# Causal mask added on the Vector engine in the row-maximum step of the attention scores

A Trainium2 kernel in raw Bass, reviewed for correctness before it was run.

## The reference

~~~python
import numpy as np
import jax
import jax.numpy as jnp
def _softmax(x, axis=-1):
    return jax.nn.softmax(x, axis=axis)
def _gelu(x):
    return jax.nn.gelu(x, approximate=True)
def _silu(x):
    return jax.nn.silu(x)
def _sigmoid(x):
    return jax.nn.sigmoid(x)
def _layernorm(x, axis=-1, eps=1e-05):
    m = jnp.mean(x, axis=axis, keepdims=True)
    v = jnp.var(x, axis=axis, keepdims=True)
    return (x - m) / jnp.sqrt(v + eps)
def _scatter_add(tgt, idx, src, axis=0):
    return tgt.at[idx].add(src)
def _segment_sum(src, seg, n):
    return jax.ops.segment_sum(src, seg, n)
kernel_name = 'mk_recurrent_d1_jaxref_r8_885042'
def setup_inputs(seed: int=0):
    np.random.seed(seed)
    _w = jnp.asarray
    def _L0_attn_setup():
        import jax, jax.numpy as jnp
        import numpy as np
        NUM_HEADS = 16
        NUM_UNITS = 128
        NEG = -2.0 ** 32 + 1.0
        EPS = 1e-08
        def _attention(x, Wq, bq, Wk, bk, Wv, bv, gamma, beta):
            B, T, C = x.shape
            H = NUM_HEADS
            U = NUM_UNITS
            dh = U // H
            Q = jax.nn.relu(x @ Wq + bq)
            K = jax.nn.relu(x @ Wk + bk)
            V = jax.nn.relu(x @ Wv + bv)
            Qh = Q.reshape(B, T, H, dh)
            Kh = K.reshape(B, T, H, dh)
            Vh = V.reshape(B, T, H, dh)
            scores = jnp.einsum('bqhd,bkhd->bhqk', Qh, Kh) / np.sqrt(dh)
            key_mask = jnp.sign(jnp.abs(jnp.sum(x, axis=-1)))
            scores = jnp.where(key_mask[:, None, None, :] == 0, NEG, scores)
            tril = jnp.tril(jnp.ones((T, T), dtype=scores.dtype))
            scores = jnp.where(tril[None, None, :, :] == 0, NEG, scores)
            attn = jax.nn.softmax(scores, axis=-1)
            query_mask = jnp.sign(jnp.abs(jnp.sum(x, axis=-1)))
            attn = attn * query_mask[:, None, :, None]
            out = jnp.einsum('bhqk,bkhd->bqhd', attn, Vh).reshape(B, T, U)
            out = out + x
            mean = jnp.mean(out, axis=-1, keepdims=True)
            var = jnp.mean((out - mean) ** 2, axis=-1, keepdims=True)
            normalized = (out - mean) / jnp.sqrt(var + EPS)
            return gamma * normalized + beta
        key = jax.random.key(seed)
        ks = jax.random.split(key, 8)
        B, T, C = (2, 256, 128)
        U = NUM_UNITS
        x = jax.random.normal(ks[0], (B, T, C), dtype=jnp.float32)
        s = 1.0 / np.sqrt(C)
        Wq = jax.random.normal(ks[1], (C, U), dtype=jnp.float32) * s
        Wk = jax.random.normal(ks[2], (C, U), dtype=jnp.float32) * s
        Wv = jax.random.normal(ks[3], (C, U), dtype=jnp.float32) * s
        bq = jnp.zeros((U,), dtype=jnp.float32)
        bk = jnp.zeros((U,), dtype=jnp.float32)
        bv = jnp.zeros((U,), dtype=jnp.float32)
        gamma = jnp.ones((U,), dtype=jnp.float32)
        beta = jnp.zeros((U,), dtype=jnp.float32)
        return {'x': x, 'Wq': Wq, 'bq': bq, 'Wk': Wk, 'bk': bk, 'Wv': Wv, 'bv': bv, 'gamma': gamma, 'beta': beta}
    _L0_attn_in = _L0_attn_setup()
    def _L0_ffn_setup():
        import jax, jax.numpy as jnp
        import numpy as np
        MICRO_BATCHES = 2
        TOP_K = 2
        NUM_EXPERTS = 8
        B, S, D = (4, 512, 128)
        H = 4 * D
        key = jax.random.key(seed)
        ks = jax.random.split(key, 8)
        s = 0.02
        return {'x': jax.random.normal(ks[0], (B, S, D), jnp.float32), 'ln_scale': jnp.ones((D,), jnp.float32), 'ln_bias': jnp.zeros((D,), jnp.float32), 'attn_w': jax.random.normal(ks[1], (D, D), jnp.float32) * s, 'attn_b': jnp.zeros((D,), jnp.float32), 'gate_w': jax.random.normal(ks[2], (NUM_EXPERTS, D), jnp.float32) * s, 'w1': jax.random.normal(ks[3], (NUM_EXPERTS, D, H), jnp.float32) * s, 'b1': jnp.zeros((NUM_EXPERTS, H), jnp.float32), 'w2': jax.random.normal(ks[4], (NUM_EXPERTS, H, D), jnp.float32) * s, 'b2': jnp.zeros((NUM_EXPERTS, D), jnp.float32), 'next_w': jax.random.normal(ks[5], (D, D), jnp.float32) * s, 'next_b': jnp.zeros((D,), jnp.float32)}
    _L0_ffn_in = _L0_ffn_setup()
    _d = {'L0_attn_x': _L0_attn_in['x'], 'L0_attn_Wq': _L0_attn_in['Wq'], 'L0_attn_bq': _L0_attn_in['bq'], 'L0_attn_Wk': _L0_attn_in['Wk'], 'L0_attn_bk': _L0_attn_in['bk'], 'L0_attn_Wv': _L0_attn_in['Wv'], 'L0_attn_bv': _L0_attn_in['bv'], 'L0_attn_gamma': _L0_attn_in['gamma'], 'L0_attn_beta': _L0_attn_in['beta'], 'L0_ffn_ln_scale': _L0_ffn_in['ln_scale'], 'L0_ffn_ln_bias': _L0_ffn_in['ln_bias'], 'L0_ffn_attn_w': _L0_ffn_in['attn_w'], 'L0_ffn_attn_b': _L0_ffn_in['attn_b'], 'L0_ffn_gate_w': _L0_ffn_in['gate_w'], 'L0_ffn_w1': _L0_ffn_in['w1'], 'L0_ffn_b1': _L0_ffn_in['b1'], 'L0_ffn_w2': _L0_ffn_in['w2'], 'L0_ffn_b2': _L0_ffn_in['b2'], 'L0_ffn_next_w': _L0_ffn_in['next_w'], 'L0_ffn_next_b': _L0_ffn_in['next_b']}
    _x0 = _d['L0_attn_x']
    _d['L0_attn_x'] = jax.random.normal(jax.random.fold_in(jax.random.key(seed), 1), (8, 512, 128), dtype=_x0.dtype)
    del _x0
    return _d
def reference(L0_attn_x, L0_attn_Wq, L0_attn_bq, L0_attn_Wk, L0_attn_bk, L0_attn_Wv, L0_attn_bv, L0_attn_gamma, L0_attn_beta, L0_ffn_ln_scale, L0_ffn_ln_bias, L0_ffn_attn_w, L0_ffn_attn_b, L0_ffn_gate_w, L0_ffn_w1, L0_ffn_b1, L0_ffn_w2, L0_ffn_b2, L0_ffn_next_w, L0_ffn_next_b):
    def _L0_attn_ref(x, Wq, bq, Wk, bk, Wv, bv, gamma, beta):
        import jax, jax.numpy as jnp
        import numpy as np
        NUM_HEADS = 16
        NUM_UNITS = 128
        NEG = -2.0 ** 32 + 1.0
        EPS = 1e-08
        def _attention(x, Wq, bq, Wk, bk, Wv, bv, gamma, beta):
            B, T, C = x.shape
            H = NUM_HEADS
            U = NUM_UNITS
            dh = U // H
            Q = jax.nn.relu(x @ Wq + bq)
            K = jax.nn.relu(x @ Wk + bk)
            V = jax.nn.relu(x @ Wv + bv)
            Qh = Q.reshape(B, T, H, dh)
            Kh = K.reshape(B, T, H, dh)
            Vh = V.reshape(B, T, H, dh)
            scores = jnp.einsum('bqhd,bkhd->bhqk', Qh, Kh) / np.sqrt(dh)
            key_mask = jnp.sign(jnp.abs(jnp.sum(x, axis=-1)))
            scores = jnp.where(key_mask[:, None, None, :] == 0, NEG, scores)
            tril = jnp.tril(jnp.ones((T, T), dtype=scores.dtype))
            scores = jnp.where(tril[None, None, :, :] == 0, NEG, scores)
            attn = jax.nn.softmax(scores, axis=-1)
            query_mask = jnp.sign(jnp.abs(jnp.sum(x, axis=-1)))
            attn = attn * query_mask[:, None, :, None]
            out = jnp.einsum('bhqk,bkhd->bqhd', attn, Vh).reshape(B, T, U)
            out = out + x
            mean = jnp.mean(out, axis=-1, keepdims=True)
            var = jnp.mean((out - mean) ** 2, axis=-1, keepdims=True)
            normalized = (out - mean) / jnp.sqrt(var + EPS)
            return gamma * normalized + beta
        return _attention(x, Wq, bq, Wk, bk, Wv, bv, gamma, beta)
    def _L0_ffn_ref(x, ln_scale, ln_bias, attn_w, attn_b, gate_w, w1, b1, w2, b2, next_w, next_b):
        import jax, jax.numpy as jnp
        import numpy as np
        MICRO_BATCHES = 2
        TOP_K = 2
        NUM_EXPERTS = 8
        B, S, D = (4, 512, 128)
        H = 4 * D
        b, s, d = x.shape
        flat = x.reshape(b * s, d)
        mu = jnp.mean(flat, axis=-1, keepdims=True)
        var = jnp.mean((flat - mu) ** 2, axis=-1, keepdims=True)
        xn = (flat - mu) * jax.lax.rsqrt(var + 1e-05) * ln_scale + ln_bias
        x_attn = xn @ attn_w.T + attn_b + flat
        logits = x_attn @ gate_w.T
        _vals, _idx = jax.lax.top_k(logits, TOP_K)
        e = w1.shape[0]
        n = b * s // (MICRO_BATCHES * e)
        xe = x_attn.reshape(MICRO_BATCHES, e, n, d)
        h = jax.nn.gelu(jnp.einsum('mend,edh->menh', xe, w1) + b1[None, :, None, :], approximate=False)
        eo = jnp.einsum('menh,ehd->mend', h, w2) + b2[None, :, None, :]
        eo = eo.reshape(b * s, d)
        out = jax.nn.gelu(eo @ next_w.T + next_b, approximate=False)
        return out.reshape(b, s, d)
    x = L0_attn_x
    xn = _layernorm(x, axis=-1)
    s = _L0_attn_ref(xn, L0_attn_Wq, L0_attn_bq, L0_attn_Wk, L0_attn_bk, L0_attn_Wv, L0_attn_bv, L0_attn_gamma, L0_attn_beta)
    g = _silu(_L0_ffn_ref(xn, L0_ffn_ln_scale, L0_ffn_ln_bias, L0_ffn_attn_w, L0_ffn_attn_b, L0_ffn_gate_w, L0_ffn_w1, L0_ffn_b1, L0_ffn_w2, L0_ffn_b2, L0_ffn_next_w, L0_ffn_next_b))
    x = x + s * g
    return x
_drawn_inputs = setup_inputs
def setup_inputs(seed=0):
    import zlib
    import numpy as np
    out = dict(_drawn_inputs(seed))
    spreads = {'L0_attn_bq': (0.0, 0.8),
     'L0_attn_bk': (0.0, 0.8),
     'L0_attn_bv': (0.0, 0.8),
     'L0_attn_gamma': (1.0, 0.6),
     'L0_attn_beta': (0.0, 0.8),
     'L0_ffn_ln_scale': (1.0, 0.6),
     'L0_ffn_ln_bias': (0.0, 0.8),
     'L0_ffn_attn_b': (0.0, 0.8),
     'L0_ffn_b1': (0.0, 0.8),
     'L0_ffn_b2': (0.0, 0.8),
     'L0_ffn_next_b': (0.0, 0.8)}
    factors = {'L0_attn_Wq': 8.0,
     'L0_attn_Wk': 8.0,
     'L0_attn_Wv': 8.0,
     'L0_ffn_attn_w': 8.0,
     'L0_ffn_w1': 8.0,
     'L0_ffn_w2': 8.0,
     'L0_ffn_next_w': 7.827}
    for name, (base, spread) in spreads.items():
        noise = np.random.default_rng([zlib.crc32(name.encode()), seed]).standard_normal(out[name].shape)
        drawn = base * np.exp(spread * noise) if base else spread * noise
        out[name] = jnp.asarray(drawn.astype(out[name].dtype))
    for name, factor in factors.items():
        out[name] = (out[name] * factor).astype(out[name].dtype)
    return out
~~~

## The kernel before

This version passed the check below.

Parts that the change does not touch are left out, as marked.

~~~python
from contextlib import ExitStack
import concourse.bass as bass
from concourse import mybir
F32 = mybir.dt.float32
BF16 = mybir.dt.bfloat16
I32 = mybir.dt.int32
ALU = mybir.AluOpType
ACT = mybir.ActivationFunctionType
AX = mybir.AxisListType
P = 128
B, T, C = 8, 512, 128
HEADS, DH = 16, 8
E, HID = 8, 512
MB = 2
NT = B * T // P
TB = T // P
STEPS = B // MB
MT = NT // MB
GROUPS = ((0, 2 * TB), (2 * TB, NT - 2 * TB))
EC = T // 2
HC = HID // P
G = 4
NG = HEADS // G
PARTS = 3
VW = DH + 1
SPLIT = PARTS * PARTS * DH
MROW = SPLIT
COPIES = (PARTS, 2 * PARTS - 1)
BIG = 2.0 ** 100
SCALE = float(DH) ** -0.5
RSQRT_SEED = 0x5F3759DF
# ... lines 32 to 44 left out
def rsqrt_newton(link, dve, y, t, a, steps):
    link(dve.tensor_scalar(t.bitcast(I32), a.bitcast(I32), 1, None, ALU.logical_shift_right))
    link(dve.tensor_scalar(y.bitcast(I32), t.bitcast(I32), -1, RSQRT_SEED, ALU.mult, ALU.add))
    for _ in range(steps):
        link(dve.tensor_tensor(t, y, y, ALU.mult))
        link(dve.tensor_tensor(t, t, a, ALU.mult))
        link(dve.tensor_scalar(t, t, -0.5, 1.5, ALU.mult, ALU.add))
        link(dve.tensor_tensor(y, y, t, ALU.mult))
def row_sum(link, dve, total, s16, s8, s4, s2, src):
    add = dve.tensor_tensor
    link(dve.tensor_reduce(s16, src.rearrange("p n (k l) -> p n l k", l=16), AX.X, ALU.add))
    v = s16.rearrange("p n (a b l) -> p n a b l", a=2, b=2)
    link(add(s8, v[:, :, :, 0, :], v[:, :, :, 1, :], ALU.add))
    link(add(s4, s8[:, :, 0, :], s8[:, :, 1, :], ALU.add))
    v = s4.rearrange("p n (a b) -> p n a b", b=2)
    link(add(s2, v[:, :, :, 0], v[:, :, :, 1], ALU.add))
    link(add(total, s2[:, :, 0], s2[:, :, 1], ALU.add))
def build(nc, x, wq, wk, wv, wattn, wnext, w1, w2, cols, rows, out):
    with ExitStack() as ctx:
        build_program(nc, ctx, x, wq, wk, wv, wattn, wnext, w1, w2, cols, rows, out)
def build_program(nc, ctx, x, wq, wk, wv, wattn, wnext, w1, w2, cols, rows, out):
    def sb(name, shape, dt=F32, where=ctx):
        return where.enter_context(nc.sbuf_tensor(name, shape, dt))
    def sem(name):
        return ctx.enter_context(nc.semaphore(name))
    x_tiles = x.rearrange("b (n p) c -> p (b n) c", p=P)
    out_tiles = out.rearrange("b (n p) c -> p (b n) c", p=P)
    q_dram = nc.dram_tensor("q_scratch", (B, PARTS, DH, HEADS, T), BF16, kind="Internal").ap()
    k_dram = nc.dram_tensor("k_scratch", (B, 2 * PARTS - 1, DH, HEADS, T), BF16, kind="Internal").ap()
    mask_dram = nc.dram_tensor("mask_scratch", (NT, P), BF16, kind="Internal").ap()
    x_all = sb("x_all", [P, NT, C])
    xn_all = sb("xn_all", [P, NT, C])
    gate_all = sb("gate_all", [P, NT, C])
    v_all = sb("v_all", [P, NT, HEADS * VW])
    zero_all = sb("zero_all", [P, NT])
    live_all = sb("live_all", [P, NT])
    ones_b = sb("ones_b", [PARTS, T], BF16)
    ident = sb("ident", [P, P])
    ident_b = sb("ident_b", [P, P], BF16)
    causal = sb("causal", [P, P], BF16)
    causalT = sb("causalT", [P, P], BF16)
    rows_sb = sb("rows_sb", [P, 4, C])
    STACK = MROW + 1 + PARTS
    UNIT_DMAS = 16 * (2 * PARTS + 1)
    w1_room, w2_room = sb("w1_room", [P, E * HID]), sb("w2_room", [P, E * HC * C])
    assert NG * G * T == 2 * E * HID == 2 * E * HC * C
    w1_sb = w1_room[:, :].rearrange("p (e h) -> p e h", e=E)
    w2_sb = w2_room[:, :].rearrange("p (e j d) -> p e j d", e=E, j=HC)
    def stack_of(room):
        return room[:, :].bitcast(BF16).rearrange("p (g h t) -> p g h t", g=NG, h=G)
    qx, kx = [stack_of(w1_room)], [stack_of(w2_room)]
    stack_in = [[sem(f"stack_in{par}_{g}") for g in range(NG)] for par in range(2)]
    ones_in = [sem("ones_in_even"), sem("ones_in_odd")]
    banks = ctx.enter_context(nc.psum_tensor("banks", [P, 8, 512], F32))
    def load_queries(sp, b, par, g):
        src = q_dram[bass.ds(b, 1), :, :, G * g:G * g + G, :].rearrange("b p d h t -> (b p d) (h t)")
        for r in range(PARTS):
            sp.dma_start(qx[par][PARTS * DH * r:PARTS * DH * (r + 1), g].rearrange("p h t -> p (h t)"),
                         src).then_inc(stack_in[par][g], 16)
    def load_keys(sp, b, par, g):
        for r in range(PARTS):
            src = k_dram[bass.ds(b, 1), r:r + PARTS, :, G * g:G * g + G, :].rearrange("b p d h t -> (b p d) (h t)")
            sp.dma_start(kx[par][PARTS * DH * r:PARTS * DH * (r + 1), g].rearrange("p h t -> p (h t)"),
                         src).then_inc(stack_in[par][g], 16)
    def load_mask(sp, b, par, g):
        src = mask_dram[bass.ds(b * TB, TB), :].rearrange("n t -> (n t)")
        sp.dma_start(kx[par][MROW:MROW + 1, g],
                     src.unsqueeze(0).unsqueeze(0).broadcast_to([1, G, T])).then_inc(stack_in[par][g], 16)
    def load_ones(sp, par):
        sp.dma_start(qx[par][MROW:MROW + 1].rearrange("p g h t -> p (g h) t"),
                     ones_b[0:1, :].unsqueeze(1).broadcast_to([1, HEADS, T])).then_inc(ones_in[par], 16)
        sp.dma_start(kx[par][MROW + 1:STACK].rearrange("p g h t -> p (g h) t"),
                     ones_b[:, :].unsqueeze(1).broadcast_to([PARTS, HEADS, T])).then_inc(ones_in[par], 16)
    with ExitStack() as one:
        def s1(name, shape, dt=F32):
            return sb(name, shape, dt, one)
        wq_sb, wk_sb, wv_sb = s1("wq_sb", [P, C]), s1("wk_sb", [P, C]), s1("wv_sb", [P, C])
        wattn_sb, wnext_sb = s1("wattn_sb", [P, C]), s1("wnext_sb", [P, C])
        cols_sb = s1("cols_sb", [P, cols.shape[1]])
        bq, bk, ln_scale, ln_bias, attn_b = (cols_sb[:, k:k + 1] for k in range(5))
        b2 = [cols_sb[:, 5 + e:6 + e] for e in range(E)]
        b1 = [[cols_sb[:, 5 + E + HC * e + j:6 + E + HC * e + j] for j in range(HC)] for e in range(E)]
# ... lines 127 to 154 left out
        TRX, TRL, QB, KB, VB, XB, H0B = range(7)
        x_in = [sem(f"x_in{k}") for k in range(len(GROUPS))]
        rows_in, bias_ready = sem("rows_in"), sem("bias_ready")
        pool_self = sem("pool_self")
        w_in, w_ffn_in = sem("w_in"), sem("w_ffn_in")
        blank, consts = sem("blank"), sem("consts")
        dve_self, act_self = sem("dve_self"), sem("act_self")
        xn_ready, sums_ready = sem("xn_ready"), sem("sums_ready")
# ... lines 163 to 179 left out
        with nc.Block() as block:
# ... lines 181 to 184 left out
                    if k == 0:
                        sp.dma_start(rows_sb[:, :, :],
                                     rows.unsqueeze(0).broadcast_to([P, 4, C])).then_inc(rows_in, 16)
                    if k == 1:
                        for dst, src in ((wq_sb, wq), (wk_sb, wk), (wattn_sb, wattn), (wv_sb, wv), (wnext_sb, wnext)):
                            sp.dma_start(dst[:, :], src).then_inc(w_in, 16)
                        sp.dma_start(cols_sb[:, :], cols).then_inc(w_in, 16)
                sp.dma_start(w1_sb, w1.rearrange("e d h -> d e h")).then_inc(w_ffn_in, 16)
                sp.dma_start(w2_sb.rearrange("p e j d -> p (e j) d"),
                             w2.rearrange("e (j p) d -> p (e j) d", p=P)).then_inc(w_ffn_in, 16)
                with sp.Fori(0, MB) as m:
                    tok = Tokens(sp)
                    for n in range(STEPS):
                        sp.wait_ge(keep_ready, tok.next(keep_ready))
                        sp.dma_start(xn_all[:, bass.ds(m * MT + TB * n, TB), :], xn_st[:, n]).then_inc(xn_kept[n], 16)
                        for o in range(2):
                            sp.wait_ge(low_ready, tok.next(low_ready))
                            for k in range(COPIES[o]):
                                dst = (q_dram, k_dram)[o][bass.ds(m * STEPS + n, 1), k].rearrange("b d h t -> (b h) d t")
                                sp.dma_start(dst, parts[:, o, k % PARTS, :]).then_inc(parts_out[o], 16)
                    tok.settle()
                sp.wait_ge(w1_done, MB * STEPS)
                load_queries(sp, 0, 0, 0)
                load_queries(sp, 0, 0, 1)
                sp.wait_ge(w2_done, MB * STEPS)
                load_keys(sp, 0, 0, 0)
                load_ones(sp, 0)
                load_keys(sp, 0, 0, 1)
                sp.wait_ge(mask_out, 16)
                load_mask(sp, 0, 0, 0)
                load_mask(sp, 0, 0, 1)
            @block.gpsimd
            def _(pool):
                pool.memset(ident[:, :], 0.0).then_inc(blank, 1)
                pool.memset(ident_b[:, :], 0.0).then_inc(blank, 1)
                pool.memset(causal[:, :], 0.0).then_inc(blank, 1)
                pool.memset(causalT[:, :], 0.0).then_inc(blank, 1)
                pool.memset(ones_p[:, :], 1.0).then_inc(blank, 1)
                pool.memset(ones_b[:, :], 1.0).then_inc(blank, 1)
                pool.memset(bias_rows[:, :, :], 0.0).then_inc(blank, 1)
                pool.wait_ge(blank, 7)
                for t in (ident, ident_b):
                    pool.affine_select(out=t[:, :], in_=t[:, :], compare_op=ALU.not_equal, fill=1.0, base=0,
                                       pattern=[[-1, P]], channel_multiplier=1).then_inc(blank, 1)
                pool.affine_select(out=causal[:, :], in_=causal[:, :], compare_op=ALU.is_ge, fill=-BIG, base=0,
                                   pattern=[[-1, P]], channel_multiplier=1).then_inc(blank, 1)
                pool.affine_select(out=causalT[:, :], in_=causalT[:, :], compare_op=ALU.is_ge, fill=-BIG, base=0,
                                   pattern=[[1, P]], channel_multiplier=-1).then_inc(blank, 1)
                pool.memset(v_all[:, :, :], 1.0).then_inc(blank, 1)
                pool.wait_ge(blank, 12)
                pool.sem_inc(consts, 2)
                pool.sem_inc(gate_done, 1)
                chain = [0]
                def link(ins):
                    chain[0] += 1
                    ins.then_inc(pool_self, 1)
                    pool.wait_ge(pool_self, chain[0])
                pool.wait_ge(rows_in, 16)
                both = rows_sb[:, 0:2, :]
                link(pool.tensor_copy(bias_part[:, 0], both))
                link(pool.tensor_tensor(bias_rest[:, :, :], both, bias_part[:, 0], ALU.subtract))
                link(pool.tensor_copy(bias_part[:, 1], bias_rest[:, :, :]))
                link(pool.tensor_tensor(bias_part[:, 2], bias_rest[:, :, :], bias_part[:, 1], ALU.subtract))
                for p in range(PARTS):
                    on_p = slice(32 * p, 32 * p + 1)
                    link(pool.tensor_copy(bias_rows[on_p, :, :], bias_part[on_p, p]))
                pool.sem_inc(bias_ready, 1)
                pool.sem_inc(blank, -12)
            @block.vector
            def _(dve):
                chain = [0]
                def link(ins):
                    chain[0] += 1
                    ins.then_inc(dve_self, 1)
                    dve.wait_ge(dve_self, chain[0])
                tt = dve.tensor_tensor
                def variances(group):
                    t0, n = group
                    at = slice(t0, t0 + n)
                    xg = x_all[:, at, :]
                    row_sum(link, dve, mean[:, at], s16[:, at, :], s8[:, at, :, :], s4[:, at, :], s2[:, at, :], xg)
                    link(dve.tensor_scalar(mean[:, at], mean[:, at], 1.0 / C, None, ALU.mult))
                    link(tt(cen[:, at, :], xg, mean[:, at].unsqueeze(2).broadcast_to([P, n, C]), ALU.subtract))
                    link(tt(work[:, at, :], cen[:, at, :], cen[:, at, :], ALU.mult))
                    link(dve.tensor_reduce(win[:, at, :], work[:, at, :].rearrange("p n (w k) -> p n w k", k=32),
                                           AX.X, ALU.add))
                    link(tt(var[:, at], win[:, at, 0], win[:, at, 1], ALU.add))
                    link(tt(var[:, at], var[:, at], win[:, at, 2], ALU.add))
                    link(tt(var[:, at], var[:, at], win[:, at, 3], ALU.add))
                    link(dve.tensor_scalar(a[:, at], var[:, at], 1.0 / C, 1e-5, ALU.mult, ALU.add))
                def roots(group):
                    at = slice(group[0], group[0] + group[1])
                    a_, y_, t_, s_, sh_, sl_, r_, nr_, rem_ = (v[:, at] for v in (a, y, t, s, sh, sl, r, nr, rem))
                    rsqrt_newton(link, dve, y_, t_, a_, 3)
                    link(tt(s_, a_, y_, ALU.mult))
                    link(dve.tensor_scalar(sh_.bitcast(I32), s_.bitcast(I32), TOP12, None, ALU.bitwise_and))
                    link(tt(sl_, s_, sh_, ALU.subtract))
                    link(tt(t_, sh_, sh_, ALU.mult))
                    link(tt(rem_, a_, t_, ALU.subtract))
                    link(tt(t_, sh_, sl_, ALU.mult))
                    link(dve.scalar_tensor_tensor(out=rem_, in0=t_, scalar=-2.0, in1=rem_, op0=ALU.mult, op1=ALU.add))
                    link(tt(t_, sl_, sl_, ALU.mult))
                    link(tt(rem_, rem_, t_, ALU.subtract))
                    link(tt(t_, rem_, y_, ALU.mult))
                    link(dve.scalar_tensor_tensor(out=s_, in0=t_, scalar=0.5, in1=s_, op0=ALU.mult, op1=ALU.add))
                    link(dve.tensor_scalar(sh_.bitcast(I32), s_.bitcast(I32), TOP12, None, ALU.bitwise_and))
                    link(tt(sl_, s_, sh_, ALU.subtract))
                    link(dve.reciprocal(r_, s_))
                    link(dve.tensor_scalar(nr_, r_, -1.0, None, ALU.mult))
                def quotients(m, n):
# ... lines 295 to 302 left out
                    for in0, by, in1, op, dst in (
                            (qhi, sh, cu, ALU.subtract, wu), (qlo, sh, wu, ALU.add, wu),
                            (qhi, sl, wu, ALU.add, wu), (qlo, sl, wu, ALU.add, wu),
                            (wu, nr, quo, ALU.add, xn_st[:, n])):
                        for k in range(TB):
                            at = m * MT + TB * n + k
# ... lines 309 to 313 left out
                def second_roots(group):
# ... lines 315 to 317 left out
                    link(tt(v2[:, at], v2[:, at], r[:, at], ALU.mult))
                    link(dve.tensor_scalar(v2[:, at], v2[:, at], 1e-5, None, ALU.add))
                    rsqrt_newton(link, dve, y2[:, at], t[:, at], v2[:, at], 3)
                def sums(m, n):
# ... lines 322 to 339 left out
                def gate(tok, i):
                    dve.wait_ge(tah_ready, tok.next(tah_ready))
                    link(dve.scalar_tensor_tensor(out=gate_all[:, TB * i:TB * i + TB, :].rearrange("p n c -> p (n c)"),
                                                  in0=tah[:, :], scalar=1.0, in1=gel[:, :],
                                                  op0=ALU.add, op1=ALU.mult))
                    dve.sem_inc(gate_done, 1)
                tok = Tokens(dve)
# ... lines 347 to 368 left out
                dve.sem_inc(sums_ready, 1)
                link(dve.tensor_scalar(live_all[:, :], zero_all[:, :], -1.0, 1.0, ALU.mult, ALU.add))
                dve.tensor_scalar(mask_b[:, :], zero_all[:, :], -BIG, None, ALU.mult).then_inc(mask_ready, 1)
                rests(tok)
                gate(tok, MB * STEPS - 2)
# ... lines 374 to 377 left out
            def _(act):
# ... lines 379 to 413 left out
                with act.Fori(0, MB) as m:
                    tok = Tokens(act)
                    for n in range(STEPS):
# ... lines 417 to 427 left out
                        for h in range(2):
                            bank = H0B if h == 0 else QB
                            for j in range(HC):
                                if j % 2 == 0:
# ... lines 432 to 454 left out
            def _(pe):
# ... lines 456 to 477 left out
                with pe.Fori(0, MB) as m:
# ... lines 479 to 489 left out
                    for n in range(STEPS):
# ... lines 491 to 504 left out
                        for h in range(2):
                            bank = H0B if h == 0 else QB
                            if h == 1:
                                pe.wait_ge(vb_free, tok.next(vb_free))
                            for j in range(HC):
                                ins = mm(banks[:, bank + j // 2, EC * (j % 2):EC * (j % 2) + EC],
                                         w1_sb[:, 2 * n + h, P * j:P * j + P], xaT[:, EC * h:EC * h + EC],
                                         start=True, stop=True)
                                if h == 0 and j == 0:
                                    ins.then_inc(norm_free, 1)
                                if j % 2 == 1:
                                    ins.then_inc(h_done, 1)
                        for h in range(2):
                            pe.wait_ge(hid_ready, tok.next(hid_ready))
                            for j in range(HC):
                                ins = mm(banks[:, XB, EC * h:EC * h + EC], w2_sb[:, 2 * n + h, j, :],
                                         hid[:, h, j, :], start=(j == 0), stop=(j == HC - 1))
                                if h == 0 and j == 0:
                                    ins.then_inc(w1_done, 1)
                        ins.then_inc(eo_done, 1)
                        second_normed(tok, (n + 1) % STEPS)
                        normed(tok, (n + 1) % STEPS)
                        next_product()
                        attn_product(tok, n + 1)
                    tok.settle()
                pe.wait_ge(mask_ready, 1)
                pe.transpose(banks[:, TRX, :].bitcast(BF16)[0:NT, 0:P], mask_b[:, :],
                             ident_b[:, :]).then_inc(maskT_done, 1)
    with ExitStack() as two:
        def s2b(name, shape, dt=F32):
            return sb(name, shape, dt, two)
        SCHUNKS = ([(3, (h,)) for h in range(G)] + [(2, (h,)) for h in range(G)]
                   + [(1, (0, 1)), (1, (2, 3)), (0, (0, 1)), (0, (2, 3))])
        KCHUNKS = [(TB - 1 - q, heads) for q, heads in SCHUNKS]
        NCH, RING = len(SCHUNKS), 3
        assert NCH % RING == 0
        PT0 = [sum(G * (T - P * i) for i in range(k)) for k in range(TB + 1)]
        vg = s2b("vg", [P, NG, TB, G * VW])
        pt = s2b("pt", [P, PT0[TB]])
        mx = s2b("mx", [P, 2, G, TB])
        mneg = s2b("mneg", [P, 2, G * TB])
        mparts = s2b("mparts", [P, 2, P], BF16)
        mT = s2b("mT", [PARTS * G * TB, 2, P], BF16)
        ots = s2b("ots", [P, T])
        rec = s2b("rec", [P, TB, G])
        att = s2b("att", [P, TB, C])
        res = s2b("res", [P, TB, C])
        seed = s2b("seed", [P, 2, TB])
        newton = s2b("newton", [P, TB])
        mix = s2b("mix", [P, 2, TB, C])
        mixed = s2b("mixed", [P, TB, C])
        half = s2b("half", [P, 2, C])
        stats = s2b("stats2", [P, TB, 6])
        aggr = s2b("aggr2", [P, TB, 2])
        bits = s2b("bits", [P, TB])
        for name, stacks in (("q_odd", qx), ("k_odd", kx)):
            stacks.append(stack_of(s2b(name, [P, E * HID])))
        S0, ST0, OT, MISC = 0, RING, 2 * RING, 2 * RING + 1
        mrow_in = [sem("mrow_in0"), sem("mrow_in1")]
        s_done, s_free = sem("s_done"), sem("s_free")
        mparts_ready, mt_done, mT_ready, misc_free = (sem(n) for n in (
            "mparts_ready", "mt_done", "mT_ready", "misc_free"))
        st_done, exp_done, p_free = sem("st_done"), sem("exp_done"), sem("p_free")
        ot_done, ots_ready, otr_done = sem("ot_done"), sem("ots_ready"), sem("otr_done")
        dve_self, act_self, pool_self = sem("dve_self2"), sem("act_self2"), sem("pool_self2")
        mx_ready, stats_ready, res_free, out_ready, out_stored, out_free = (sem(n) for n in (
            "mx_ready", "stats_ready", "res_free", "out_ready", "out_stored", "out_free"))
        factors_ready, half_out = sem("factors_ready"), sem("half_out")
        with nc.Block() as block:
            @block.sync
            def _(sp):
                def maxima(tok, par, g):
                    sp.wait_ge(mT_ready, tok.next(mT_ready))
                    sp.dma_start(qx[par][MROW + 1:STACK, g].rearrange("p h (n t) -> p (h n) t", t=P),
                                 mT[:, g % 2, :]).then_inc(mrow_in[g % 2], 16)
                def load(b, par, g):
                    load_queries(sp, b, par, g)
                    load_keys(sp, b, par, g)
                    load_mask(sp, b, par, g)
                def batch(tok, b):
                    par, first, last = b % 2, b == 0, b == B - 1
                    for g in range(NG):
                        if g < NG - 1:
                            maxima(tok, par, g + 1)
                        elif not last:
# ... lines 590 to 615 left out
            def _(pool):
# ... lines 617 to 623 left out
                def maxima(tok, u):
                    pool.wait_ge(mx_ready, tok.next(mx_ready))
                    part = [mparts[:, u % 2, G * TB * p:G * TB * (p + 1)] for p in range(PARTS)]
                    link(pool.tensor_scalar(mneg[:, 0], mx[:, u % 2].rearrange("p h n -> p (h n)"), -1.0, None, ALU.mult))
                    link(pool.tensor_copy(part[0], mneg[:, 0]))
                    link(tt(mneg[:, 1], mneg[:, 0], part[0], ALU.subtract))
# ... lines 630 to 633 left out
                def normalise(tok):
                    var, y = seed[:, 0], seed[:, 1]
                    pool.wait_ge(stats_ready, tok.next(stats_ready))
                    for _ in range(3):
                        link(tt(newton[:, :], y, y, ALU.mult))
                        link(tt(newton[:, :], newton[:, :], var, ALU.mult))
                        link(pool.tensor_scalar(newton[:, :], newton[:, :], -0.5, 1.5, ALU.mult, ALU.add))
                        link(tt(y, y, newton[:, :], ALU.mult))
                    link(tt(mix[:, 0], res[:, :, :], aggr[:, :, 0:1].broadcast_to([P, TB, C]), ALU.subtract))
                    link(tt(mix[:, 1], mix[:, 0], y.unsqueeze(2).broadcast_to([P, TB, C]), ALU.mult))
                    pool.sem_inc(res_free, 1)
                def mix_out(tok, b):
                    at = bass.ds(b * TB, TB)
                    link(tt(mix[:, 0], mix[:, 1], half[:, 0:1, :].broadcast_to([P, TB, C]), ALU.mult))
                    link(tt(mix[:, 1], mix[:, 0], half[:, 1:2, :].broadcast_to([P, TB, C]), ALU.add))
                    link(tt(mix[:, 0], mix[:, 1], gate_all[:, at, :], ALU.mult))
                    pool.wait_ge(out_free, tok.next(out_free))
                    tt(mixed[:, :, :], mix[:, 0], x_all[:, at, :], ALU.add).then_inc(out_ready, 1)
                def last_factors(tok, b):
                    at = bass.ds(b * TB, TB)
                    link(tt(mix[:, 1], gate_all[:, at, :], half[:, 1:2, :].broadcast_to([P, TB, C]), ALU.mult))
                    link(tt(mix[:, 1], mix[:, 1], x_all[:, at, :], ALU.add))
                    pool.wait_ge(out_free, tok.next(out_free))
                    link(tt(mix[:, 0], gate_all[:, at, :], half[:, 0:1, :].broadcast_to([P, TB, C]), ALU.mult))
                    pool.sem_inc(factors_ready, 1)
                def batch(tok, b):
                    first, last = b == 0, b == B - 1
                    for g in range(NG):
                        if not (last and g >= NG - 2):
                            maxima(tok, g + 2)
                        if g == 0 and not first:
                            values_in(b, NG - 1)
                        if g > 0 and not last:
                            values_in(b + 1, g - 1)
                        if g == 1 and not first:
                            normalise(tok)
                        if g == 2 and not first:
                            mix_out(tok, b - 1)
                    if last:
                        last_factors(tok, b)
                for g in range(NG):
                    values_in(0, g)
                link(pool.memset(mparts[:, :, :], 0.0))
                tok = Tokens(pool)
                for u in range(2):
                    maxima(tok, u)
                for b in range(B):
                    batch(tok, b)
            @block.vector
            def _(dve):
                chain = [0]
                def link(ins):
                    chain[0] += 1
                    ins.then_inc(dve_self, 1)
                    dve.wait_ge(dve_self, chain[0])
                tt = dve.tensor_tensor
                def chunk(tok, u, c):
                    q, heads = SCHUNKS[c]
                    w = P * (q + 1)
                    dve.wait_ge(s_done, tok.next(s_done))
                    ins = dve.tensor_reduce(mx[:, u % 2, heads[0]:heads[-1] + 1, q],
                                            banks[:, S0 + c % RING, 0:w * len(heads)].rearrange(
                                                "p (h k) -> p h k", k=w), AX.X, ALU.max)
                    if c + 1 < len(SCHUNKS):
                        ins.then_inc(s_free, 1)
                    else:
                        link(ins)
                        dve.sem_inc(s_free, 1)
                        dve.sem_inc(mx_ready, 1)
                def attended(tok, b, g):
                    dve.wait_ge(otr_done, tok.next(otr_done))
                    v = banks[:, MISC, :].rearrange("p (n j w) -> p n j w", n=TB, j=G)
                    link(dve.reciprocal(rec[:, :, :], v[:, :, :, DH]))
                    live = live_all[:, bass.ds(b * TB, TB)].unsqueeze(2).broadcast_to([P, TB, G])
                    link(tt(rec[:, :, :], rec[:, :, :], live, ALU.mult))
                    link(tt(att[:, :, G * DH * g:G * DH * (g + 1)].rearrange("p n (j d) -> p n j d", d=DH),
                            v[:, :, :, 0:DH], rec[:, :, :].unsqueeze(3).broadcast_to([P, TB, G, DH]), ALU.mult))
                    dve.sem_inc(misc_free, 1)
                def last_rows():
                    link(dve.tensor_scalar(seed[:, 0], aggr[:, :, 1], 1e-8, None, ALU.add))
                    rsqrt_newton(link, dve, seed[:, 1], bits[:, :], seed[:, 0], 3)
                    dve.wait_ge(factors_ready, 1)
                    for k in range(0, TB, 2):
                        two = slice(k, k + 2)
                        for i in (k, k + 1):
                            ins = dve.tensor_scalar(res[:, i, :], res[:, i, :], aggr[:, i, 0:1], seed[:, 1, i:i + 1],
                                                    ALU.subtract, ALU.mult)
                        link(ins)
                        link(tt(res[:, two, :], res[:, two, :], mix[:, 0, two, :], ALU.mult))
                        tt(mixed[:, two, :], res[:, two, :], mix[:, 1, two, :], ALU.add).then_inc(half_out, 1)
                def batch_stats(tok, b, piece):
                    if piece == 0:
                        dve.wait_ge(res_free, tok.next(res_free))
                        link(tt(res[:, :, :], att[:, :, :], xn_all[:, bass.ds(b * TB, TB), :], ALU.add))
                    if piece == 1:
                        for k in range(TB):
                            ins = dve.bn_stats(stats[:, k, :], res[:, k, :])
                        link(ins)
                    if piece == 2:
                        for k in range(TB):
                            ins = dve.bn_aggr(aggr[:, k, :], stats[:, k, :])
                        link(ins)
                    if piece == 3:
                        link(dve.tensor_scalar(seed[:, 0], aggr[:, :, 1], 1e-8, None, ALU.add))
                        rsqrt_newton(link, dve, seed[:, 1], bits[:, :], seed[:, 0], 0)
                        dve.sem_inc(stats_ready, 1)
# ... lines 740 to 759 left out
                link(dve.memset(banks[:, OT, :], 0.0))
                dve.sem_inc(s_free, RING)
                dve.sem_inc(res_free, 1)
                dve.sem_inc(misc_free, 1)
# ... lines 764 to 770 left out
            def _(act):
# ... lines 772 to 784 left out
                def batch(tok, b):
                    first, last = b == 0, b == B - 1
                    for g in range(NG):
                        for j, (k, heads) in enumerate(KCHUNKS):
                            act.wait_ge(st_done, tok.next(st_done))
                            if heads[0] == 0 and k < TB - 1:
                                act.wait_ge(p_free, tok.next(p_free))
                            act.activation(weights(k, heads[0], len(heads)),
                                           banks[:, ST0 + j % RING, 0:(T - P * k) * len(heads)],
                                           ACT.Exp, scale=SCALE).then_inc(exp_done, 1)
                            if j == 3 and not (first and g == 0):
# ... lines 796 to 798 left out
                    if last:
                        output(tok)
                act.sem_inc(exp_done, RING)
                act.sem_inc(p_free, 3)
                tok = Tokens(act)
# ... lines 804 to 807 left out
            def _(pe):
                mm = pe.matmul
                def chunk(tok, par, u, c):
                    q, heads = SCHUNKS[c]
                    g, w = u % NG, P * (q + 1)
                    by = par if u < NG else 1 - par
                    pe.wait_ge(s_free, tok.next(s_free))
                    for i, h in enumerate(heads):
                        o = banks[:, S0 + c % RING, w * i:w * i + w]
                        mm(o, qx[by][0:MROW + 1, g, h, P * q:P * q + P], kx[by][0:MROW + 1, g, h, 0:w],
                           start=True, stop=False)
# ... lines 819 to 825 left out
                def keys(tok, par, g, j):
                    k, heads = KCHUNKS[j]
                    n = T - P * k
                    pe.wait_ge(exp_done, tok.next(exp_done))
                    for i, h in enumerate(heads):
                        o = banks[:, ST0 + j % RING, n * i:n * i + n]
                        mm(o, kx[par][0:STACK, g, h, P * k:P * k + P], qx[par][0:STACK, g, h, P * k:T],
                           start=True, stop=False)
                        ins = mm(o[:, 0:P], ident_b[:, :], causalT[:, :], start=False, stop=True)
                    ins.then_inc(st_done, 1)
                def values(g, k):
                    n = T - P * k
                    for h in range(G):
                        ins = mm(banks[32 * h:32 * h + VW, OT, P * k:T], vg[:, g, k, VW * h:VW * h + VW],
                                 pt[:, PT0[k] + h * n:PT0[k] + h * n + n], start=(k == 0), stop=(k == TB - 1),
                                 skip_group_check=True)
                    ins.then_inc(ot_done if k == TB - 1 else p_free, 1)
                def outputs(tok):
                    pe.wait_ge(ots_ready, tok.next(ots_ready))
# ... lines 845 to 848 left out
                def batch(tok, b):
                    par, first, last = b % 2, b == 0, b == B - 1
                    for g in range(NG):
# ... lines 852 to 855 left out
                        for j in range(NCH):
# ... lines 857 to 860 left out
                            if j == 10:
                                values(g, 0)
                                values(g, 1)
                            for c in ((), (0,), (1,), (2, 3))[j] if j < 4 else (j,):
                                if not ahead:
                                    break
                                if first and (g, c) == (2, 0):
                                    pe.wait_ge(ones_in[1], 32)
                                if c == 0:
                                    loaded = stack_in[par if g + 2 < NG else 1 - par][(g + 2) % NG]
                                    pe.wait_ge(loaded, tok.next(loaded, UNIT_DMAS))
                                chunk(tok, par, g + 2, c)
# ... lines 873 to 876 left out
                    if last:
                        pe.wait_ge(exp_done, tok.next(exp_done, RING))
                        values(NG - 1, TB - 2)
                        values(NG - 1, TB - 1)
# ... lines 881 to 891 left out
_COLS = ["L0_attn_bq", "L0_attn_bk", "L0_ffn_ln_scale", "L0_ffn_ln_bias", "L0_ffn_attn_b"]
_ROWS = ["L0_attn_bv", "L0_ffn_next_b", "L0_attn_gamma", "L0_attn_beta"]
def kernel(**inputs):
# ... lines 895 to 909 left out
    for name, v in arrays.items():
        v = np.ascontiguousarray(v)
        maps[f"in_{name}_dram"] = v
        args.append(nc.dram_tensor(f"in_{name}_dram", v.shape, mybir.dt.from_np(v.dtype), kind="ExternalInput").ap())
    args.append(nc.dram_tensor("out_0_dram", (B, T, C), F32, kind="ExternalOutput").ap())
# ... lines 915 to 918 left out
~~~

## The change

The row maximum of each one-head score chunk now comes from one fused Vector instruction. It adds a causal bar to the scores in PSUM and reduces by maximum straight into `mx`. A constant tile `bars` holds zeros followed by the triangular bar, so that its last `w` columns line up with any chunk of width `w`. A scratch tile `barred` takes the elementwise result, which nothing reads, while the two-head chunks keep the plain reduction.

~~~diff
--- before.py
+++ after.py
@@ -82,8 +82,9 @@
     ident = sb("ident", [P, P])
     ident_b = sb("ident_b", [P, P], BF16)
     causal = sb("causal", [P, P], BF16)
     causalT = sb("causalT", [P, P], BF16)
+    bars = sb("bars", [P, T], BF16)
     rows_sb = sb("rows_sb", [P, 4, C])
     STACK = MROW + 1 + PARTS
     UNIT_DMAS = 16 * (2 * PARTS + 1)
     w1_room, w2_room = sb("w1_room", [P, E * HID]), sb("w2_room", [P, E * HC * C])
@@ -221,18 +222,21 @@
                 pool.memset(causalT[:, :], 0.0).then_inc(blank, 1)
                 pool.memset(ones_p[:, :], 1.0).then_inc(blank, 1)
                 pool.memset(ones_b[:, :], 1.0).then_inc(blank, 1)
                 pool.memset(bias_rows[:, :, :], 0.0).then_inc(blank, 1)
-                pool.wait_ge(blank, 7)
+                pool.memset(bars[:, :], 0.0).then_inc(blank, 1)
+                pool.wait_ge(blank, 8)
                 for t in (ident, ident_b):
                     pool.affine_select(out=t[:, :], in_=t[:, :], compare_op=ALU.not_equal, fill=1.0, base=0,
                                        pattern=[[-1, P]], channel_multiplier=1).then_inc(blank, 1)
                 pool.affine_select(out=causal[:, :], in_=causal[:, :], compare_op=ALU.is_ge, fill=-BIG, base=0,
                                    pattern=[[-1, P]], channel_multiplier=1).then_inc(blank, 1)
+                pool.affine_select(out=bars[:, T - P:T], in_=bars[:, T - P:T], compare_op=ALU.is_ge, fill=-BIG, base=0,
+                                   pattern=[[-1, P]], channel_multiplier=1).then_inc(blank, 1)
                 pool.affine_select(out=causalT[:, :], in_=causalT[:, :], compare_op=ALU.is_ge, fill=-BIG, base=0,
                                    pattern=[[1, P]], channel_multiplier=-1).then_inc(blank, 1)
                 pool.memset(v_all[:, :, :], 1.0).then_inc(blank, 1)
-                pool.wait_ge(blank, 12)
+                pool.wait_ge(blank, 14)
                 pool.sem_inc(consts, 2)
                 pool.sem_inc(gate_done, 1)
                 chain = [0]
                 def link(ins):
@@ -248,9 +252,9 @@
                 for p in range(PARTS):
                     on_p = slice(32 * p, 32 * p + 1)
                     link(pool.tensor_copy(bias_rows[on_p, :, :], bias_part[on_p, p]))
                 pool.sem_inc(bias_ready, 1)
-                pool.sem_inc(blank, -12)
+                pool.sem_inc(blank, -14)
             @block.vector
             def _(dve):
                 chain = [0]
                 def link(ins):
@@ -545,8 +549,9 @@
         mneg = s2b("mneg", [P, 2, G * TB])
         mparts = s2b("mparts", [P, 2, P], BF16)
         mT = s2b("mT", [PARTS * G * TB, 2, P], BF16)
         ots = s2b("ots", [P, T])
+        barred = s2b("barred", [P, T], BF16)
         rec = s2b("rec", [P, TB, G])
         att = s2b("att", [P, TB, C])
         res = s2b("res", [P, TB, C])
         seed = s2b("seed", [P, 2, TB])
@@ -690,11 +695,16 @@
                 def chunk(tok, u, c):
                     q, heads = SCHUNKS[c]
                     w = P * (q + 1)
                     dve.wait_ge(s_done, tok.next(s_done))
-                    ins = dve.tensor_reduce(mx[:, u % 2, heads[0]:heads[-1] + 1, q],
-                                            banks[:, S0 + c % RING, 0:w * len(heads)].rearrange(
-                                                "p (h k) -> p h k", k=w), AX.X, ALU.max)
+                    if len(heads) == 1:
+                        s = banks[:, S0 + c % RING, 0:w]
+                        ins = dve.tensor_tensor_reduce(barred[:, 0:w], s, bars[:, T - w:T], 1.0, -BIG, ALU.add, ALU.max,
+                                                       mx[:, u % 2, heads[0], q:q + 1])
+                    else:
+                        ins = dve.tensor_reduce(mx[:, u % 2, heads[0]:heads[-1] + 1, q],
+                                                banks[:, S0 + c % RING, 0:w * len(heads)].rearrange(
+                                                    "p (h k) -> p h k", k=w), AX.X, ALU.max)
                     if c + 1 < len(SCHUNKS):
                         ins.then_inc(s_free, 1)
                     else:
                         link(ins)
~~~

## The check

The check is the build for the chip, then a run in the instruction-level simulator with its race detector on. The run must end, and the outputs must be finite and agree with the reference within bounds. The ways it can end:

A. it passes
B. a data race: two accesses to the same memory (SBUF, PSUM or DRAM) that nothing orders, a PSUM bank conflict among them
C. a semaphore race: a wait that different increments can meet, or an increment or clear that is not ordered with a wait and can change what the wait sees
D. deadlock or hang: instructions wait on each other for ever, whether the build finds the cycle, the simulator stops, or the run times out
E. NaN or inf turns up in an output or on the way
F. wrong values: finite, but they differ from the reference by more than the check allows
G. a read of memory that was never written or still holds another tile's data, or an access out of bounds
H. the build refuses the kernel: no space, an operand or instruction that the hardware rules do not allow, or a check of the builder such as low-precision accumulation
I. the chip stops the program with an error

## The review, before the run

**Constants on GpSimd.** `bars` is zeroed by the eighth memset, and `pool.wait_ge(blank, 8)` covers it before the select rewrites its last block. The selects are `ident`, `ident_b`, `causal`, `bars` and `causalT`. Five selects plus the `v_all` memset bring the count to 14. `pool.wait_ge(blank, 14)` and `sem_inc(blank, -14)` match. The Vector engine reads `bars` only in the second block, after `consts` and the block's end. Safe.

**Geometry.** Single-head chunks are c = 0..7, with q = 3 (w = 512) and q = 2 (w = 384). `bars[:, T - w:T]` puts the triangle over columns w-128..w-1, which are keys 128q..128q+127. The pattern p - j >= 0 is the one used for `causal`. Safe.

**Numerics.** No tensor-engine line changes, so the existing mask matmul still runs and the bar is added twice. Barred entries reach about -2^101, finite in fp32 and bf16. The start value -BIG lies below every live score. Rounding through a bf16 result would shift a whole row's maximum, which cancels in softmax because the sum uses the same weights. Safe.

**Operands.** There is one PSUM input, one SBUF input, an SBUF bf16 output and an fp32 `[P, 1]` accumulator `mx[:, u % 2, heads[0], q:q + 1]`. The one-PSUM-input rule holds. The argument order and support for add/max with mixed dtypes cannot be confirmed from the text, so a small risk of refusal remains.

**Space.** Persistent tiles come to about 103.5 KiB per partition, and the second block adds about 70 KiB. That is well under 208 KiB. The first block gains only 1 KiB, though some of its declarations are hidden.

**`mx` and semaphores.** Chunks 8..11 still use `tensor_reduce`. The last one is linked before `dve.sem_inc(mx_ready, 1)`, so the earlier accumulator writes are complete. Each chunk still gives one `s_free`, and the ring of three PSUM banks is unchanged. Safe.

**`barred`: least trusted.** There is one scratch tile. Eight instructions per unit write `barred[:, 0:w]`, always from column 0. For c < 11 the code only does `ins.then_inc(s_free, 1)`. There is no `link`, so this code never makes the Vector queue wait on its own completion between these chunks.

The only wait before the next write is `dve.wait_ge(s_done, tok.next(s_done))`. `s_free` starts at `RING` = 3. The tensor engine therefore produces chunks 0, 1 and 2 without any Vector completion. Chunk 3 needs `s_free` = 4, so it is the first that implies chunk 0 is finished.

In general, chunk c+3 is ordered after chunk c through `s_free` and `s_done`, but chunks c+1 and c+2 are not. The write of chunk 1 covers the same 512 columns as that of chunk 0, and no semaphore orders the two.

The Trainium skill's VectorE page says an instruction that is not held may start before its predecessor ends, and that the pipeline drain is not a visibility fence. The measured hazard there is read-after-write. Two writes in one in-order pipe probably land in order, and no one reads `barred`. Whether this passes depends on whether the detector accepts program order for write-after-write on one engine. The visible Vector code never relies on that: its reused scratch, such as `t`, `rec` and `bits`, is rewritten after a `link`. A ring of three `barred` tiles indexed by `c % RING` would be ordered by the existing semaphores, and a `link` on each single-head chunk would also close it.

No line closes this suspicion, so a reported write/write race on `barred` is the likeliest first failure. A pass is close behind.

Chances: A 0.39, B 0.46, C 0.01, D 0.01, E 0.01, F 0.03, G 0.01, H 0.07, I 0.01.

Forecast: B

## The result

The version failed with a data race.

~~~text
RaceCondition: Single-core race (core 0)
WRITE(barred) without proper synchronization with prior op WRITE(barred) which is DVE instruction #413, but this WRITE is only synchronized with DVE instructions through #412.
Prior Instruction I-2642 : DVE TENSOR_TENSOR_REDUCE_ADD_MAX wait:S[s_done]>=1 out=[dt.bfloat16@barred_set:[[512, 128], [1, 512]], dt.float32@mx_set+3:[[32, 128], [1, 1]]] in=[dt.float32@banks_set:[[4096, 128], [1, 512]], dt.bfloat16@bars_set:[[512, 128], [1, 512]], -1267650600228229400000000000000, 1] isa_opcode=174 verify=True op_name=TENSOR_TENSOR_REDUCE_ADD_MAX rd1_en=True subdim=0 shape=CustomDveShape.TTSS imm2=0.0 row=1 perf_max=0 stateful=False 
Current Instruction I-2644 : DVE TENSOR_TENSOR_REDUCE_ADD_MAX wait:S[s_done]>=2 out=[dt.bfloat16@barred_set:[[512, 128], [1, 512]], dt.float32@mx_set+7:[[32, 128], [1, 1]]] in=[dt.float32@banks_set+512:[[4096, 128], [1, 512]], dt.bfloat16@bars_set:[[512, 128], [1, 512]], -1267650600228229400000000000000, 1] isa_opcode=174 verify=True op_name=TENSOR_TENSOR_REDUCE_ADD_MAX rd1_en=True subdim=0 shape=CustomDveShape.TTSS imm2=0.0 row=1 perf_max=0 stateful=False 
~~~

## The repair

A later version passed the same check. Against the failing version:

~~~diff
--- before.py
+++ after.py
@@ -544,19 +544,18 @@
         assert NCH % RING == 0
         PT0 = [sum(G * (T - P * i) for i in range(k)) for k in range(TB + 1)]
         vg = s2b("vg", [P, NG, TB, G * VW])
         pt = s2b("pt", [P, PT0[TB]])
         mx = s2b("mx", [P, 2, G, TB])
         mneg = s2b("mneg", [P, 2, G * TB])
         mparts = s2b("mparts", [P, 2, P], BF16)
         mT = s2b("mT", [PARTS * G * TB, 2, P], BF16)
         ots = s2b("ots", [P, T])
-        barred = s2b("barred", [P, T], BF16)
         rec = s2b("rec", [P, TB, G])
         att = s2b("att", [P, TB, C])
         res = s2b("res", [P, TB, C])
         seed = s2b("seed", [P, 2, TB])
         newton = s2b("newton", [P, TB])
         mix = s2b("mix", [P, 2, TB, C])
         mixed = s2b("mixed", [P, TB, C])
         half = s2b("half", [P, 2, C])
         stats = s2b("stats2", [P, TB, 6])
@@ -692,19 +691,19 @@
                     ins.then_inc(dve_self, 1)
                     dve.wait_ge(dve_self, chain[0])
                 tt = dve.tensor_tensor
                 def chunk(tok, u, c):
                     q, heads = SCHUNKS[c]
                     w = P * (q + 1)
                     dve.wait_ge(s_done, tok.next(s_done))
                     if len(heads) == 1:
                         s = banks[:, S0 + c % RING, 0:w]
-                        ins = dve.tensor_tensor_reduce(barred[:, 0:w], s, bars[:, T - w:T], 1.0, -BIG, ALU.add, ALU.max,
+                        ins = dve.tensor_tensor_reduce(s, s, bars[:, T - w:T], 1.0, -BIG, ALU.add, ALU.max,
                                                        mx[:, u % 2, heads[0], q:q + 1])
                     else:
                         ins = dve.tensor_reduce(mx[:, u % 2, heads[0]:heads[-1] + 1, q],
                                                 banks[:, S0 + c % RING, 0:w * len(heads)].rearrange(
                                                     "p (h k) -> p h k", k=w), AX.X, ALU.max)
                     if c + 1 < len(SCHUNKS):
                         ins.then_inc(s_free, 1)
                     else:
                         link(ins)
@@ -818,21 +817,23 @@
             def _(pe):
                 mm = pe.matmul
                 def chunk(tok, par, u, c):
                     q, heads = SCHUNKS[c]
                     g, w = u % NG, P * (q + 1)
                     by = par if u < NG else 1 - par
                     pe.wait_ge(s_free, tok.next(s_free))
                     for i, h in enumerate(heads):
                         o = banks[:, S0 + c % RING, w * i:w * i + w]
-                        mm(o, qx[by][0:MROW + 1, g, h, P * q:P * q + P], kx[by][0:MROW + 1, g, h, 0:w],
-                           start=True, stop=False)
-                        ins = mm(o[:, w - P:w], ident_b[:, :], causal[:, :], start=False, stop=True)
+                        barred = len(heads) > 1
+                        ins = mm(o, qx[by][0:MROW + 1, g, h, P * q:P * q + P], kx[by][0:MROW + 1, g, h, 0:w],
+                                 start=True, stop=not barred)
+                        if barred:
+                            ins = mm(o[:, w - P:w], ident_b[:, :], causal[:, :], start=False, stop=True)
                     ins.then_inc(s_done, 1)
                 def maxima(tok, u):
                     pe.wait_ge(mparts_ready, tok.next(mparts_ready))
                     pe.wait_ge(misc_free, tok.next(misc_free))
                     pe.transpose(banks[:, MISC, :].bitcast(BF16)[:, 0:P], mparts[:, u % 2],
                                  ident_b[:, :]).then_inc(mt_done, 1)
                 def keys(tok, par, g, j):
                     k, heads = KCHUNKS[j]
                     n = T - P * k
~~~

## Which parts matter

Each of these was run through the same check:

- only the part of the repair at lines 701 to 701 (from `ins = dve.tensor_tensor_reduce(barred[:, 0:w], s, bars[:, T - w:T], 1.`) of the failing version: passed the check
- only the part of the repair at lines 827 to 829 (from `mm(o, qx[by][0:MROW + 1, g, h, P * q:P * q + P], kx[by][0:MROW + 1, g,`) of the failing version: failed with a data race, as before

## Why

The fault is one scratch tile, `barred = s2b("barred", [P, T], BF16)`, written by consecutive Vector instructions with no wait that orders them. Each of the eight single-head chunks of a unit runs `dve.tensor_tensor_reduce(barred[:, 0:w], s, ...)`, and the write always starts at column 0.

The tool's message identifies the pair. The prior instruction waits for `S[s_done]>=1`, writes `dt.float32@mx_set+3` and reads `banks_set` at offset 0. The current one waits for `S[s_done]>=2`, writes `mx_set+7` and reads `banks_set+512`. `mx` is `[P, 2, G, TB]` with `TB` = 4, so offset 3 is head 0, q = 3 and offset 7 is head 1, q = 3. Each chunk gives one `s_done`, so these are chunks 0 and 1 of the first unit. Both have w = 512 and write the same 512 columns of `barred`.

The only wait in front of chunk 1 is `dve.wait_ge(s_done, tok.next(s_done))`, which the tensor engine satisfies. The Vector engine gives `dve.sem_inc(s_free, RING)` with `RING` = 3 at the start. The tensor engine can therefore fill banks 0, 1 and 2 before any chunk is reduced. `s_done` at 2 proves that chunk 1's scores exist, but says nothing about chunk 0 on the Vector engine.

Chunk 0 only does `ins.then_inc(s_free, 1)`. There is no `link` on that branch, so the Vector queue does not wait for it. Here the detector does not take program order on the Vector engine as completion. It sees the second write "only synchronized with DVE instructions through #412", while the first is #413.

The earlier code had the same spacing without this trouble. `tensor_reduce` wrote only `mx`, at a different place for each chunk of a unit, and read banks in a ring of three.

The runs of parts decide what repairs it. Line 701 alone passes: the output becomes `s`, the bank slice that the instruction reads. Chunks 0, 1 and 2 then write three different banks. Chunk 3 returns to bank 0, but only after the tensor engine has waited for chunk 0's `s_free` and raised a new `s_done`. The next matmul there has `start=True`, so it overwrites the modified scores. This is a cure: the shared bytes are gone, and the reuse that remains is carried by semaphores already present.

The tensor-engine edit at lines 827 to 829, run alone, fails with the race as before. It only drops the causal matmul for single-head chunks, which the bars made redundant. Deleting the `barred` declaration is clean-up, since line 701 leaves it unused.

The failing run stopped at the race, so it does not show whether its values would have agreed with the reference. Line 701 alone passed with the bar added twice, so the double mask is harmless there, with an fp32 result in place of the bf16 scratch. A ring of three scratch tiles indexed by `c % RING`, or a `link` on each single-head chunk, should also order the writes; not run.

## On a chip

Most likely only the checker objects, because nothing reads `barred`, a name that the change itself introduced, and the maxima go to separate words of `mx`. This rests on the code. The Trainium skill's VectorE page measures stale reads after an unwaited write on that engine, but shows nothing about two writes to the same bytes.

## The review in hindsight

The forecast was right, and the pair it worked out, chunks 0 and 1 over the same 512 columns, is the pair that the tool reported. The deciding step was to count `s_free` from `RING` = 3 and conclude that "chunk c+3 is ordered after chunk c through `s_free` and `s_done`, but chunks c+1 and c+2 are not". It had already noticed that the `c < 11` branch has no `link`.

What it left open was whether the detector accepts program order for write-after-write on one engine, and that kept A at 0.39. The evidence it cited, that the reused scratch it could see is rewritten only after a `link`, pointed to the answer. It offered a ring of three tiles or a `link` as fixes. The one that was run, writing back into the score bank that the ring already protects, it did not mention.

## What to carry to other kernels

When a reduction is replaced by a fused instruction that also has an elementwise output, treat that output as a new buffer and ask what orders each write to it after the one before, even if nothing reads it. In this hand-synchronised code the race detector counted two unwaited Vector writes to the same bytes as a race although both run on one engine. A semaphore ring of depth three orders uses three apart, so a single scratch tile inside it is unprotected. Candidates are a scratch of the ring's depth, indexed as the ring is, and a buffer that the ring already guards; for either, check that each reuse is ordered and that nothing still needs the contents the write destroys.
